# A change to a kernel

A Trainium2 kernel in raw Bass. Each change is traced through the code before it is run; then its result is given, and at the end why.

## The inputs

From the reference program:

~~~python
kernel_name = 'mk_conv_preact_d1_conv_nchw256_r2_ec796a'
_drawn_inputs = setup_inputs
def setup_inputs(seed: int=0):
    np.random.seed(seed)
    _w = jnp.asarray
    def _rec_inputs():
        import jax
        import jax.numpy as jnp
        _gk = jax.random.key(seed)
        x = -0.0002928 + 1 * jax.random.normal(jax.random.fold_in(_gk, 1), (4, 128, 32, 32), jnp.float32)
        return x
    x = _rec_inputs()
    def _L0_conv_setup():
        import jax, jax.numpy as jnp
        import numpy as np
        THRESHOLD = 10.0
        K = 24
        EPS = 1e-09
        BN_EPS = 1e-05
        key = jax.random.key(seed)
        k0, k1, k2, k3 = jax.random.split(key, 4)
        B, C, H, W = (4, 128, 32, 32)
        x = jax.random.normal(k0, (B, C, H, W), jnp.float32)
        fc_w = jax.random.normal(k1, (C, C), jnp.float32) * (1.0 / np.sqrt(C))
        fc_b = jax.random.normal(k2, (C,), jnp.float32) * 0.01
        dist_w = jax.random.normal(k3, (32, C), jnp.float32) * (1.0 / np.sqrt(C))
        bn_gamma = jnp.ones((C,), jnp.float32)
        bn_beta = jnp.zeros((C,), jnp.float32)
        return {'x': x, 'fc_w': fc_w, 'fc_b': fc_b, 'dist_w': dist_w, 'bn_gamma': bn_gamma, 'bn_beta': bn_beta}
    _L0_conv_all = _L0_conv_setup()
    _L0_conv_in = {k: v for k, v in _L0_conv_all.items() if k in ('fc_w', 'fc_b', 'dist_w', 'bn_gamma', 'bn_beta')}
    del _L0_conv_all
    return {'x': x, 'L0_conv_fc_w': _L0_conv_in['fc_w'], 'L0_conv_fc_b': _L0_conv_in['fc_b'], 'L0_conv_dist_w': _L0_conv_in['dist_w'], 'L0_conv_bn_gamma': _L0_conv_in['bn_gamma'], 'L0_conv_bn_beta': _L0_conv_in['bn_beta']}
def setup_inputs(seed=0):
    import zlib
    import numpy as np
    out = dict(_drawn_inputs(seed))
    spreads = {'L0_conv_bn_gamma': (1.0, 0.2), 'L0_conv_bn_beta': (0.0, 0.1)}
    factors = {}
    for name, (base, spread) in spreads.items():
        noise = np.random.default_rng([zlib.crc32(name.encode()), seed]).standard_normal(out[name].shape)
        drawn = base * np.exp(spread * noise) if base else spread * noise
        out[name] = jnp.asarray(drawn.astype(out[name].dtype))
    for name, factor in factors.items():
        out[name] = (out[name] * factor).astype(out[name].dtype)
    return out
~~~

## The kernel

This version passes the check below. Parts that the changes do not touch are left out, as marked.

~~~python
from contextlib import ExitStack
import concourse.bass as bass
from concourse import mybir
from concourse.alu_op_type import AluOpType as ALU
import numpy as np
ACT = mybir.ActivationFunctionType
AX = mybir.AxisListType
F32 = mybir.dt.float32
BF16 = mybir.dt.bfloat16
F32R = mybir.dt.float32r
I32 = mybir.dt.int32
P = 128
B, C, N, E = 4, 128, 1024, 32
TILES = N // P
ALL = B * TILES
HALF = N // 2
TH = TILES // 2
PIECES = 3
T_PIECES = 2
NEAREST = 24
CHUNK = 64
CHUNKS = N // CHUNK
GROUP = 4
GN_EPS, BN_EPS, DEG_EPS = 1e-5, 1e-5, 1e-9
assert GN_EPS == BN_EPS
KEYS = 8
HS = TILES
THRS = 4
FLAGS = 4
XBUFS = 3
AHEAD = 4
SCALE_STEP = 3
EMB_STEPS = {0: 1, 5: 2, 10: 3}
X_MIDDLE = {1: (0, 1), 4: (1, 0), 5: (1, 1), 10: (2, 0), 12: (2, 1), 20: (3, 0), 21: (3, 1)}
X_LOW = {2: (0, 1), 4: (1, 0), 5: (1, 1), 11: (2, 0), 13: (2, 1), 20: (3, 0), 21: (3, 1)}
WIDEN_STEPS = {6: (0, 1), 7: (2, 3), 8: (4, 5), 10: (6,), 11: (7,)}
X_STEPS = {3: [(1, 0)], 4: [(1, 1)], 8: [(2, 0)], 9: [(2, 1)], 18: [(3, 0), (3, 1)]}
T_BLOCKS = HALF // (C + 1)
T_BANKS = -(-TILES // T_BLOCKS)
ROWS = E + 2
SECOND = P // 2
LAST_IN = -float(np.nextafter(np.float32(100), np.float32(200))) / 2
FIRST_OUT = -float(np.nextafter(np.float32(-2 * LAST_IN), np.float32(200))) / 2
UNDER = 2 * P - 0.5
UNDER_LAST = P - 0.5
UNDER_BITS = int(np.float32(UNDER).view(np.int32))
UNDER_LAST_BITS = int(np.float32(UNDER_LAST).view(np.int32))
STEEP = 2.0 ** 80
KEY_SCALE = float(np.nextafter(np.float32(1), np.float32(0))) * STEEP
SELF_NOISE = 2.0 ** -11
SELF_MOST = 49.0
LOWEST = -3.0e38
HIGHEST = -1.0e-20
C_GROUP, C_IDENT, C_SQ, C_LR = 0, P, 2 * P, 3 * P
C_ONE = C_LR + 4
C_END = C_ONE + 1
def constants():
    c = np.zeros((P, C_END), np.float32)
    c[:, C_GROUP:C_GROUP + P] = np.kron(np.eye(P // GROUP), np.full((GROUP, GROUP), 1.0 / GROUP))
    c[:, C_IDENT:C_IDENT + P] = np.eye(P)
    c[:, C_ONE] = 1.0
    for row in (0, SECOND):
        for copy in (0, SECOND):
            c[row:row + E, C_SQ + copy + E:C_SQ + copy + E + 2] = -0.5
        c[row:row + E, C_LR] = c[row:row + E, C_LR + 2] = 1.0
        c[row + E, C_LR + 1] = c[row + E + 1, C_LR] = 1.0
        c[row + E, C_LR + 2] = c[row + E + 1, C_LR + 3] = 1.0
    return c
def halves():
    return [(h, slice(h * HALF, (h + 1) * HALF)) for h in range(2)]
def build(nc, x, fc_wT, fc_b, dist_wide, gamma, beta, const, norm_rows, inv_rows, out):
    ctx = ExitStack()
    with ctx:
        def sb(name, shape, dt=F32):
            return ctx.enter_context(nc.sbuf_tensor(name, shape, dt))
        def ps(name, shape, dt=F32):
            return ctx.enter_context(nc.psum_tensor(name, shape, dt))
        def sem(name):
            return ctx.enter_context(nc.semaphore(name))
# ... lines 80 to 82 left out
        cst = sb("cst", [P, C_END])
# ... lines 84 to 86 left out
        bias = sb("bias", [P, 1])
# ... lines 88 to 96 left out
        minus_half = sb("minus_half", [P, 2])
        warm = sb("warm", [P, 1])
        filler = sb("filler", [P, HALF], BF16)
        esq = sb("esq", [P, HALF])
        left = sb("left", [P, 2, N])
        right = sb("right", [P, 2, HALF])
        nsq = sb("nsq", [P, B, TILES])
# ... lines 104 to 108 left out
        key = sb("key", [P, KEYS, N])
# ... lines 110 to 118 left out
        H = sb("H", [P, HS, N], BF16)
        HT = sb("HT", [P, TILES, TILES, P], BF16)
# ... lines 121 to 132 left out
        pg = ps("pg", [P, 2, HALF])
        pt = ps("pt", [P, T_BANKS, HALF])
        po = ps("po", [P, 2, HALF])
        misc = ps("misc", [P, HALF])
        names = ("const_in d_in w_in x_in0 x_in1 x_in23 out_done setup ones_cols gstat gmean gdm gvar gsd gscale "
                 "xn0_ready xn_ready filled drained po_filled po_drained e_sq n_filled l_made r_made norm_out "
                 "x_hi x_res x_mid "
                 "x_lo limited signed marked flagged flag_read noise_made key_used h_ready h_used t_scaled t_hi "
                 "t_lo widened widened_last gvar_in bn_var rdv_ready rdv_out dvb_in spread dvb_made o_ready o_used y_ready step slow_step stats_done bn_sd "
                 "bn_affine silu_done summed filler_set").split()
        s = {n: sem("s_" + n) for n in names}
        norm_in = [sem(f"s_norm_in{b}") for b in range(B)]
        ht_in = [sem(f"s_ht_in{t}") for t in range(TILES)]
        def x_cols(b, t, q, wide=C):
            at = q * C + (q > 0)
            return xp[:, b % XBUFS, t, at:at + wide]
        T_GROUPS = [[(0, 3), (3, 1)], [(4, 2), (6, 2)]]
        def flag_at(g):
            row = g % FLAGS * (P // FLAGS)
            return misc[row:row + 1, 0:1]
        def least_at(g):
            row = g % FLAGS * (P // FLAGS)
            return least[row:row + 1, 0:1]
        g_sums = [misc, misc, pt[:, 0, :]]
        block = ctx.enter_context(nc.Block())
        first_pairs = [("key", 0, t) for t in range(AHEAD)]
        def pairs_of_step(b, t):
            got = []
            k = b * TILES + t + AHEAD
            if k < ALL:
                got.append(("key", k // TILES, k % TILES))
            if (B - 1, 0) in X_STEPS.get(b * TILES + t, []):
                got.append(("x", B - 1, 0))
            return got
        pair = {f: p for p, f in enumerate(first_pairs + [f for b in range(B) for t in range(TILES)
                                                           for f in pairs_of_step(b, t)])}
        po_pair = {("emb", 0): 0, ("x", 0): 1, ("emb", 1): 2, ("x", 1): 3, ("emb", 2): 4, ("x", 2): 5, ("emb", 3): 6}
        def x_bank(b, h):
            return (po if ("x", b) in po_pair else pg)[:, h, :]
        GATHER = {(b, t): (b - 1, n) for b in range(1, B)
                  for t, n in ((4, 8), (5, 8), (6, 8), (7, 8))[:3 if b == B - 1 else 4]}
        GATHER.update({(B - 1, 4): (B - 2, 12), (B - 1, 5): (B - 2, 12)})
        GROUPS = [(a, a + 1) for a in range(0, ALL - 6, 2)] + [(a,) for a in range(ALL - 6, ALL)]
        LEAD = {g[0]: i for i, g in enumerate(GROUPS)}
        TAIL_OF = {g[-1]: i for i, g in enumerate(GROUPS)}
        RELEASE = {k: [] for k in range(ALL + 1)}
# ... lines 179 to 181 left out
        SCATTER = {k: [] for k in range(ALL)}
# ... lines 183 to 188 left out
        WIDEN = {k: [] for k in range(ALL)}
# ... lines 190 to 194 left out
        def parts(b):
            return [(0, HALF), (HALF, 3 * HALF // 2), (3 * HALF // 2, N)] if b == B - 1 else [(0, HALF), (HALF, N)]
        def out_bank(b, i):
            a, z = parts(b)[i]
            return (pt if b == B - 1 else po)[:, i, 0:z - a]
        SILUS = [(b, a, z) for b in range(B) for a, z in ([(0, HALF), (HALF, N)] if b == 0 else
                                                          parts(b) if b == B - 1 else [(0, N)])]
        SUMS = [(b, a, z) for b in range(B) for a, z in parts(b)]
        def silus_before(b, z):
            return 1 + [sb == b and sa < z <= sz for sb, sa, sz in SILUS].index(True)
        @block.sync
        def _(sp):
            sp.dma_start(x_sb[:, 0, 0:HALF], x[0, :, 0:HALF]).then_inc(s["x_in0"], 16)
            sp.dma_start(cst[:, :], const).then_inc(s["const_in"], 16)
            sp.wait_ge(s["x_in0"], 32)
            sp.dma_start(x_sb[:, 1, :], x[1]).then_inc(s["x_in1"], 16)
            sp.dma_start(x_sb[:, 2:B, :], x[2:B].rearrange("b c n -> c b n")).then_inc(s["x_in23"], 16)
            def norms_out(b):
                sp.wait_ge(s["r_made"], b + 1)
                sp.dma_start(norm_rows[b, :].rearrange("(h n) -> h n", h=2),
                             right[E:SECOND + E + 1:SECOND, b % 2, :]).then_inc(s["norm_out"], 16)
            def norms_in(b):
                sp.wait_ge(s["norm_out"], 16 * (b + 1))
                sp.dma_start(nsq[:, b, :], norm_rows[b, :].rearrange("(t p) -> p t", p=P),
                             allow_slow_non_contiguous=True).then_inc(norm_in[b], 16)
            def inverse_out(b):
                sp.wait_ge(s["rdv_ready"], b + 1)
                sp.dma_start(inv_rows[b, :].rearrange("(t p) -> p t", p=P), rdv[:, b, :],
                             allow_slow_non_contiguous=True).then_inc(s["rdv_out"], 16)
            def inverse_in(b):
                if b > 1:
                    sp.wait_ge(s["o_used"], 2 * (b - 1))
                sp.wait_ge(s["rdv_out"], 16 * (b + 1))
                sp.dma_start(dvb[:, b % 2, :], inv_rows[b:b + 1, :].to_broadcast([P, N])).then_inc(s["dvb_in"], 16)
            def transpose(b, t):
                k = b * TILES + t
                if b > 0:
                    sp.wait_ge(s["widened"], k - TILES + 1)
                sp.wait_ge(s["h_ready"], k + 1)
                sp.dma_start_transpose(HT[:, t, :, :], H[:, k % HS, :]).then_inc(ht_in[t], 16)
            norms_out(0)
            norms_in(0)
            norms_out(1)
            norms_in(1)
            for b in range(B):
                for t in range(TILES):
                    transpose(b, t)
                    if b > 0 and t == 0:
                        inverse_in(b - 1)
                    for step, image in EMB_STEPS.items():
                        if image > 1 and b * TILES + t == step - 1:
                            norms_out(image)
                        if image > 1 and b * TILES + t == step:
                            norms_in(image)
                    if t == TILES - 1 and b < B - 1:
                        inverse_out(b)
            for i, (b, a, z) in enumerate(SUMS):
                sp.wait_ge(s["summed"], i + 1)
                sp.dma_start(out[b, :, a:z], y[:, b, a:z]).then_inc(s["out_done"], 16)
            sp.wait_ge(s["out_done"], 16 * len(SUMS))
        @block.tensor
        def _(pe):
            ident = cst[:, C_IDENT:C_IDENT + P]
            group = cst[:, C_GROUP:C_GROUP + P]
            sqsum = cst[:, C_SQ:C_SQ + P]
            def group_means(k, a, z):
                pe.wait_ge(s["gstat"], k + 1)
                pe.matmul(g_sums[k][:, 0:z - a], group, gn_mv[:, a:z, 0], start=True, stop=True).then_inc(s["gmean"], 1)
            def group_variances(k, a, z):
                pe.wait_ge(s["gdm"], k + 1)
                pe.matmul(g_sums[k][:, B:B + z - a], group, gn_q[:, a:z], start=True, stop=True).then_inc(s["gvar"], 1)
            def bank_free(p, h):
                if p > 0:
                    pe.wait_ge(s["drained"], 2 * (p - 1) + h + 1)
            def po_free(item, h):
                if po_pair[item] > 0:
                    pe.wait_ge(s["po_drained"], 2 * (po_pair[item] - 1) + h + 1)
            def embed(b):
                pe.wait_ge(s["d_in"], 16)
                if b > 0:
                    pe.wait_ge(s["xn_ready"], b)
                else:
                    pe.wait_ge(s["xn0_ready"], 2)
                for h in range(2):
                    po_free(("emb", b), h)
                    for row, half in ((0, h), (SECOND, 1 - h)):
                        rows = slice(row, row + SECOND)
                        mm = pe.matmul(po[rows, h, :], dW[:, rows], xn[:, b, half * HALF:(half + 1) * HALF], start=True,
                                       stop=False, skip_group_check=True)
                    mm.then_inc(s["po_filled"], 1)
            def norms(b):
                pe.wait_ge(s["e_sq"], b + 1)
                for h in range(2):
                    for row, half in ((0, h), (SECOND, 1 - h)):
                        rows = slice(row, row + SECOND)
                        src = slice(half * SECOND, half * SECOND + E)
                        mm = pe.matmul(po[rows, h, :], sqsum[src, rows], esq[src, :], start=False, stop=True,
                                       skip_group_check=True)
                    mm.then_inc(s["n_filled"], 1)
            def fill_x(b, h):
                if b == 0:
                    pe.wait_ge(s["w_in"], 16 * 4)
                if ("x", b) in po_pair:
                    po_free(("x", b), h)
                else:
                    bank_free(pair["x", b, 0], h)
                for i in range(TH):
                    n = h * HALF + i * P
                    mm = pe.matmul(x_bank(b, h)[:, i * C:(i + 1) * C], xn[:, b, n:n + P], wT[:, :], start=True, stop=True,
                                   skip_group_check=True)
                mm.then_inc(s["po_filled" if ("x", b) in po_pair else "filled"], 1)
            def fill_key(b, t):
                p = pair["key", b, t]
                if t == 0:
                    pe.wait_ge(s["r_made"], b + 1)
                    pe.wait_ge(s["l_made"], 2 * b + 2)
                for h in range(2):
                    bank_free(p, h)
                    rows = slice(h * SECOND, (h + 1) * SECOND)
                    at = (t * P + h * HALF) % N
                    pe.matmul(pg[:, h, :], left[rows, b % 2, at:at + P], right[rows, b % 2, :],
                              start=True, stop=True).then_inc(s["filled"], 1)
            def flag(k):
                pe.wait_ge(s["marked"], k + 1)
                if k in LEAD and LEAD[k] >= FLAGS:
                    pe.wait_ge(s["flag_read"], LEAD[k] - FLAGS + 1)
                g = LEAD[k] if k in LEAD else LEAD[k - 1]
                pe.matmul(flag_at(g), marks[:, k % THRS:k % THRS + 1], one_b[:, :], start=k in LEAD,
                          stop=k in TAIL_OF, skip_group_check=True).then_inc(s["flagged"], 1)
            def scatter(k):
                b, t = divmod(k, TILES)
                if t == 0:
                    pe.wait_ge(s["x_lo"], 2 * (b + 1))
                    if b == 0:
                        pe.wait_ge(s["ones_cols"], 1)
                        pe.wait_ge(s["gvar_in"], 1)
                    if b > 0:
                        pe.wait_ge(s["t_scaled"], 2 * b)
                pe.wait_ge(s["h_ready"], k + 1)
                for j in range(TILES):
                    lhs = H[:, k % HS, j * P:(j + 1) * P]
                    at = j % T_BLOCKS * (C + 1)
                    for q in range(PIECES):
                        wide = C + 1 if q == 0 else C
                        mm = pe.matmul(pt[:, j // T_BLOCKS, at:at + wide], lhs, x_cols(b, t, q, wide),
                                       start=(t == 0 and j % T_BLOCKS == 0 and q == 0),
                                       stop=(t == TILES - 1 and q == PIECES - 1), skip_group_check=True)
                mm.then_inc(s["h_used"], 1)
            gathered = [0] * B
            def gather(b, n):
                for i in range(gathered[b], gathered[b] + n):
# ... lines 346 to 357 left out
                    if part == 0 and j % TH == 0:
                        pe.wait_ge(s[("t_hi", "t_lo")[q]], 2 * b + j // TH + 1)
                    mm = pe.matmul(out_bank(b, part), tp[:, q, j * C:(j + 1) * C], wide[:, h, j, a - h * HALF:z - h * HALF],
                                   start=(j == 0 and q == 0), stop=(j == TILES - 1 and q == T_PIECES - 1),
                                   skip_group_check=True)
                    if q == T_PIECES - 1 and j == TILES - 1:
                        mm.then_inc(s["o_ready"], 1)
                gathered[b] += n
            def spread_inverse(b):
                pe.wait_ge(s["rdv_ready"], b + 1)
                for h in range(2):
                    pe.wait_ge(s["drained"], 2 * (len(pair) - 1) + h + 1)
                    for i in range(TH):
                        t = h * TH + i
                        mm = pe.matmul(pg[:, h, i * P:(i + 1) * P], rdv[:, b, t:t + 1].to_broadcast([P, P]), ident,
                                       start=True, stop=True, skip_group_check=True)
                    mm.then_inc(s["spread"], 1)
            def keep_busy(n):
                for i in range(n):
                    pe.matmul(pt[:, 1, :], filler[:, 0:P], filler[:, :], start=True, stop=True,
                              skip_group_check=True)
# ... lines 379 to 383 left out
            group_variances(0, 0, 1)
            keep_busy(4)
            embed(0)
            norms(0)
            group_means(1, 1, 2)
            keep_busy(3)
            fill_key(0, 0)
# ... lines 391 to 398 left out
            for b in range(B):
                for t in range(TILES):
                    k = b * TILES + t
                    if k + AHEAD < ALL:
                        fill_key((k + AHEAD) // TILES, (k + AHEAD) % TILES)
                    early = k >= ALL - 3
                    if early:
                        flag(k - 1)
                    for kk in SCATTER[k]:
                        scatter(kk)
                    if k in EMB_STEPS:
                        embed(EMB_STEPS[k])
                    if k - 1 in EMB_STEPS:
                        norms(EMB_STEPS[k - 1])
                    for bb, h in X_STEPS.get(k, []):
                        fill_x(bb, h)
                    if k == 1:
# ... lines 416 to 429 left out
        def _(act):
            act.dma_start(x_sb[:, 0, HALF:N], x[0, :, HALF:N]).then_inc(s["x_in0"], 16)
            act.dma_start(dW[:, :], dist_wide).then_inc(s["d_in"], 16)
            act.dma_start(wT[:, :], fc_wT).then_inc(s["w_in"], 16)
            act.dma_start(bias[:, :], fc_b).then_inc(s["w_in"], 16)
            act.dma_start(gb[:, 0:1], gamma).then_inc(s["w_in"], 16)
            act.dma_start(gb[:, 1:2], beta).then_inc(s["w_in"], 16)
            act.wait_ge(s["setup"], 1)
            act.activation(warm[:, :], eps_col[:, :], ACT.Sqrt)
            def group_sd(k, a, z):
                act.wait_ge(s["gvar"], k + 1)
                act.activation(gn_sd[:, a:z], g_sums[k][:, B:B + z - a], ACT.Sqrt, bias=eps_col[:, :]).then_inc(s["gsd"], 1)
            def squares(b):
                act.wait_ge(s["po_filled"], 2 * po_pair["emb", b] + 1)
                act.activation(esq[:, :], po[:, 0, :], ACT.Square).then_inc(s["e_sq"], 1)
            def copy_left(b, h):
                act.wait_ge(s["n_filled"], 2 * b + h + 1)
                act.activation(left[:, b % 2, h * HALF:(h + 1) * HALF], po[:, h, :], ACT.Identity,
                               scale=cst[:, C_LR:C_LR + 1], bias=cst[:, C_LR + 1:C_LR + 2]).then_inc(s["l_made"], 1)
            def copy_right(b):
                if b > 1:
                    act.wait_ge(s["norm_out"], 16 * (b - 1))
                act.activation(right[:, b % 2, :], po[:, 0, :], ACT.Identity, scale=cst[:, C_LR + 2:C_LR + 3],
                               bias=cst[:, C_LR + 3:C_LR + 4]).then_inc(s["r_made"], 1)
            def operands(b, h):
                copy_left(b, h)
                if h == 0:
                    copy_right(b)
                    act.wait_ge(s["r_made"], b + 1)
                act.wait_ge(s["l_made"], 2 * b + h + 1)
                act.sem_inc(s["po_drained"], 1)
            def first_operands():
                copy_left(0, 1)
                act.wait_ge(s["r_made"], 1)
                copy_left(0, 0)
                act.wait_ge(s["l_made"], 2)
                for h in range(2):
                    act.sem_inc(s["po_drained"], 1)
            def drain_x(b, h):
                cols = slice(h * HALF, (h + 1) * HALF)
                if ("x", b) in po_pair:
                    act.wait_ge(s["po_filled"], 2 * po_pair["x", b] + h + 1)
                else:
                    act.wait_ge(s["filled"], 2 * pair["x", b, 0] + h + 1)
                if b > 0:
                    act.wait_ge(s["x_lo"], 2 * (b - 1) + h + 1)
                if b >= XBUFS:
                    act.wait_ge(s["h_used"], TILES * (b - XBUFS + 1))
                act.activation(x32[:, cols], x_bank(b, h), ACT.Copy).then_inc(s["x_hi"], 1)
                act.wait_ge(s["x_hi"], 4 * b + 2 * h + 1)
                act.sem_inc(s["po_drained" if ("x", b) in po_pair else "drained"], 1)
                act.activation(x_cols(b, slice(h * TH, (h + 1) * TH), 0),
                               x32[:, cols].rearrange("p (t c) -> p t c", c=C), ACT.Copy).then_inc(s["x_hi"], 1)
            def drain_key(b, t):
                p = pair["key", b, t]
                k = b * TILES + t
                for h, cols in halves():
                    act.wait_ge(s["filled"], 2 * p + h + 1)
                    if h == 0 and k >= KEYS:
                        act.wait_ge(s["key_used"], k - KEYS + 1)
                    act.activation(key[:, k % KEYS, cols], pg[:, h, :], ACT.Copy).then_inc(s["drained"], 1)
            def adjacency(k):
                b, t = divmod(k, TILES)
                act.wait_ge(s["limited"], k + 1)
                if k >= HS:
                    act.wait_ge(s["h_used"], k - HS + 1)
                    act.wait_ge(ht_in[k % HS], 16 * (k // HS))
                act.activation(H[:, k % HS, :], key[:, k % KEYS, :], ACT.Sigmoid, scale=KEY_SCALE,
                               bias=bound[:, k % THRS:k % THRS + 1], accum_out=cs[:, b, t:t + 1]).then_inc(s["signed"], 1)
            def mark(k):
                b, t = divmod(k, TILES)
                act.wait_ge(s["signed"], k + 1)
                if k == 0:
                    act.wait_ge(s["setup"], 5)
                if k >= THRS:
                    act.wait_ge(s["flagged"], k - THRS + 1)
                act.activation(marks[:, k % THRS:k % THRS + 1], cs[:, b, t:t + 1], ACT.Sigmoid, scale=-STEEP,
                               bias=most[:, :]).then_inc(s["marked"], 1)
            def t_high(b):
                if b > 0:
                    act.wait_ge(s["o_ready"], 2 * b)
                for h, cols in halves():
                    act.wait_ge(s["t_scaled"], 2 * b + h + 1)
                    act.activation(tp[:, 0, cols], t32[:, cols], ACT.Copy).then_inc(s["t_hi"], 1)
            def widen_last():
                act.wait_ge(ht_in[TILES - 1], 16 * B)
                act.activation(wide[:, 1, TH:TILES, HALF - P:HALF], HT[:, TILES - 1, TH:TILES, :], ACT.Copy)\
                    .then_inc(s["widened_last"], 1)
            def spread_copy(b):
                for h, cols in halves():
                    act.wait_ge(s["spread"], h + 1)
                    act.activation(dvb[:, b % 2, cols], pg[:, h, :], ACT.Copy).then_inc(s["dvb_made"], 1)
            group_sd(0, 0, 1)
            squares(0)
            first_operands()
            drain_key(0, 0)
            group_sd(1, 1, 2)
# ... lines 527 to 532 left out
            for b in range(B):
                for t in range(TILES):
# ... lines 535 to 540 left out
                        t_high(b - 1)
                    if k + AHEAD < ALL:
                        drain_key((k + AHEAD) // TILES, (k + AHEAD) % TILES)
                    if k > 0:
                        mark(k - 1)
                    if k in EMB_STEPS:
                        squares(EMB_STEPS[k])
                    if k - 1 in EMB_STEPS:
                        operands(EMB_STEPS[k - 1], 0)
                    for bb, h in X_STEPS.get(k, []):
                        drain_x(bb, h)
            adjacency(ALL - 1)
            mark(ALL - 1)
# ... lines 554 to 558 left out
            for b, a, z in SILUS:
                act.activation(y[:, b, a:z], y[:, b, a:z], ACT.Silu, scale=bn_s[:, 2:3],
                               bias=bn_s[:, 3:4]).then_inc(s["silu_done"], 1)
        @block.gpsimd
        def _(pool):
# ... lines 564 to 569 left out
            def normalise(b):
                pool.tensor_scalar(xn[:, b, :], x_sb[:, b, :], gn_nm[:, b:b + 1], gn_rs[:, b:b + 1],
                                   ALU.add, ALU.mult).then_inc(s["xn_ready"], 1)
            def x_tiles(a, h):
                return a[:, h * HALF:(h + 1) * HALF].rearrange("p (t c) -> p t c", c=C)
            def x_piece(b, h, q):
                return x_cols(b, slice(h * TH, (h + 1) * TH), q)
            def x_middle(b, h):
                pool.wait_ge(s["x_hi"], 4 * b + 2 * h + 2)
                pool.tensor_tensor(x_tiles(xr32, h), x_tiles(x32, h), x_piece(b, h, 0), ALU.subtract)\
                    .then_inc(s["x_res"], 1)
                pool.wait_ge(s["x_res"], 2 * b + h + 1)
                pool.tensor_copy(x_piece(b, h, 1), x_tiles(xr32, h)).then_inc(s["x_mid"], 1)
            def x_low(b, h):
                pool.wait_ge(s["x_mid"], 2 * b + h + 1)
                pool.tensor_tensor(x_piece(b, h, 2), x_tiles(xr32, h), x_piece(b, h, 1), ALU.subtract)\
                    .then_inc(s["x_lo"], 1)
            def t_low(b):
                for h, cols in halves():
                    pool.wait_ge(s["t_hi"], 2 * b + h + 1)
                    pool.tensor_tensor(tp[:, 1, cols], t32[:, cols], tp[:, 0, cols].bitcast(F32), ALU.subtract)\
                        .then_inc(s["t_lo"], 1)
            def widen(k):
                b, t = divmod(k, TILES)
                pool.wait_ge(ht_in[t], 16 * (b + 1))
                if b > 0 and t % TH == 0:
                    pool.wait_ge(s["o_ready"], 2 * (b - 1) + t // TH + 1)
                pool.tensor_copy(wide[:, t // TH, :, t % TH * P:(t % TH + 1) * P], HT[:, t, :, :]).then_inc(s["widened"], 1)
            def widen_last():
                pool.wait_ge(ht_in[TILES - 1], 16 * B)
                pool.tensor_copy(wide[:, 1, 0:TH, HALF - P:HALF], HT[:, TILES - 1, 0:TH, :]).then_inc(s["widened_last"], 1)
            def residual(b, h):
                pool.wait_ge(s["o_used"], 2 * b + h + 1)
                pool.tensor_tensor(y[:, b, h * HALF:(h + 1) * HALF], prod[:, h, :], xn[:, b, h * HALF:(h + 1) * HALF],
                                   ALU.add).then_inc(s["y_ready"], 1)
            def group_inverse():
                pool.wait_ge(s["gvar_in"], 1)
                pool.wait_ge(s["setup"], 2)
                pool.tensor_tensor(gn_rs[:, 2:B], gn_sd[:, 2:B], minus_half[:, :], ALU.pow).then_inc(s["gscale"], 1)
            def self_noise(b):
                pool.wait_ge(norm_in[b], 16)
                if b > 0:
                    pool.wait_ge(s["noise_made"], 3 * b)
                pool.tensor_scalar(vast[:, :], nsq[:, b, :], -SELF_MOST / SELF_NOISE, LOWEST, ALU.is_lt, ALU.mult)\
                    .then_inc(s["noise_made"], 1)
                pool.tensor_scalar(noise[:, b, :], nsq[:, b, :], SELF_NOISE, HIGHEST, ALU.mult, ALU.min)\
                    .then_inc(s["noise_made"], 1)
                pool.wait_ge(s["noise_made"], 3 * b + 2)
                pool.tensor_tensor(noise[:, b, :], noise[:, b, :], vast[:, :], ALU.add).then_inc(s["noise_made"], 1)
            self_noise(0)
            pool.wait_ge(s["gscale"], 2)
# ... lines 621 to 624 left out
            pool.wait_ge(s["const_in"], 16)
            pool.tensor_copy(ident_b[:, :], cst[:, C_IDENT:C_IDENT + P]).then_inc(s["setup"], 1)
            for b in range(B):
                for t in range(TILES):
# ... lines 629 to 655 left out
        def _(dve):
            chain = [0]
            def signal(ins):
                chain[0] += 1
                ins.then_inc(s["step"], 1)
                return chain[0]
            def link(ins):
                dve.wait_ge(s["step"], signal(ins))
            def group_stats(a, z):
                for b in range(a, z):
                    for h in range(2):
                        ins = dve.bn_stats(gn_stats[:, b, h, :], x_sb[:, b, h * HALF:(h + 1) * HALF])
                return signal(ins)
            def group_moments(a, z):
                for b in range(a, z):
                    ins = dve.bn_aggr(gn_mv[:, b, :], gn_stats[:, b, :, :])
                ins.then_inc(s["gstat"], 1)
            def group_scale(k, a, z):
                dve.wait_ge(s["gmean"], k + 1)
                moved = signal(dve.tensor_tensor(gn_dm[:, a:z], gn_mv[:, a:z, 0], g_sums[k][:, 0:z - a], ALU.subtract))
                signal(dve.tensor_scalar(gn_nm[:, a:z], g_sums[k][:, 0:z - a], -1.0, None, ALU.mult))
                dve.wait_ge(s["step"], moved)
                for b in range(a, z):
                    ins = dve.scalar_tensor_tensor(gn_q[:, b:b + 1], gn_dm[:, b:b + 1], gn_dm[:, b:b + 1],
                                                   gn_mv[:, b:b + 1, 1], ALU.mult, ALU.add)
                ins.then_inc(s["gdm"], 1)
            def group_inverse(k, a, z):
                dve.wait_ge(s["gsd"], k + 1)
                dve.reciprocal(gn_rs[:, a:z], gn_sd[:, a:z]).then_inc(s["gscale"], 1)
# ... lines 685 to 694 left out
                def ahead(first, end):
                    if k + 1 < ALL:
                        candidates(k + 1, range(first, end))
# ... lines 698 to 716 left out
            def limit(k):
                b, t = divmod(k, TILES)
                if t == 0:
                    dve.wait_ge(s["noise_made"], 3 * (b + 1))
                if k >= THRS:
                    dve.wait_ge(s["signed"], k - THRS + 1)
                dve.tensor_scalar(bound[:, k % THRS:k % THRS + 1], top[:, k % THRS, 2, 7:8], noise[:, b, t:t + 1], -STEEP,
                                  ALU.min, ALU.mult).then_inc(s["limited"], 1)
            def read_flag(g):
                i = LEAD[g[0]]
                dve.wait_ge(s["flagged"], g[-1] + 1)
                dve.tensor_copy(least_at(i), flag_at(i)).then_inc(s["flag_read"], 1)
# ... lines 729 to 743 left out
                def then(ins):
                    steps[0] += 1
                    ins.then_inc(s["slow_step"], 1)
                    dve.wait_ge(s["slow_step"], steps[0])
# ... lines 748 to 777 left out
            def split_last_t(b):
                for h, cols in halves():
                    dve.wait_ge(s["t_hi"], 2 * b + h + 1)
                    dve.tensor_tensor(tp[:, 1, cols], t32[:, cols], tp[:, 0, cols].bitcast(F32), ALU.subtract)\
                        .then_inc(s["t_lo"], 1)
            def invert_dv(b):
                link(dve.tensor_scalar(rdv[:, b, :], cs[:, b, :], DEG_EPS, None, ALU.max))
                dve.reciprocal(rdv[:, b, :], rdv[:, b, :]).then_inc(s["rdv_ready"], 1)
# ... lines 786 to 797 left out
            def y_stats(b, h):
                dve.wait_ge(s["y_ready"], 2 * b + h + 1)
                return dve.bn_stats(bn_st[:, 2 * b + h, :], y[:, b, h * HALF:(h + 1) * HALF])
            dve.memset(xp[:, :, :, C:C + 1], 1.0).then_inc(s["ones_cols"], 1)
            dve.wait_ge(s["x_in0"], 32)
            dve.wait_ge(s["step"], group_stats(0, 1))
            group_moments(0, 1)
            group_scale(0, 0, 1)
            group_inverse(0, 0, 1)
            dve.wait_ge(s["gscale"], 1)
            for h, cols in halves():
                dve.tensor_scalar(xn[:, 0, cols], x_sb[:, 0, cols], gn_nm[:, 0:1], gn_rs[:, 0:1], ALU.add, ALU.mult)\
                    .then_inc(s["xn0_ready"], 1)
            dve.wait_ge(s["x_in1"], 16)
            dve.wait_ge(s["step"], group_stats(1, 2))
            group_moments(1, 2)
            dve.wait_ge(s["n_filled"], 1)
            dve.tensor_scalar(right[:, 0, :], po[:, 0, :], cst[:, C_LR + 2:C_LR + 3], cst[:, C_LR + 3:C_LR + 4],
                              ALU.mult, ALU.add).then_inc(s["r_made"], 1)
            group_scale(1, 1, 2)
            dve.wait_ge(s["x_in23"], 16)
            group_stats(2, 3)
            group_inverse(1, 1, 2)
            candidates(0, range(CHUNKS))
            dve.wait_ge(s["step"], group_stats(3, B))
            group_moments(2, B)
            for b in range(B):
                for t in range(TILES):
# ... lines 826 to 829 left out
                    if k == 2:
                        dve.wait_ge(s["gvar"], 3)
                        dve.tensor_scalar(gn_sd[:, 2:B], g_sums[2][:, B:B + 2], GN_EPS, None, ALU.add).then_inc(s["gvar_in"], 1)
                    for g in RELEASE[k]:
                        release(g)
# ... lines 835 to 862 left out
            dve.wait_ge(s["stats_done"], 1)
            dve.tensor_scalar(bn_s[:, 0:1], bn_mv[:, 1:2], BN_EPS, None, ALU.add).then_inc(s["bn_var"], 1)
            link(dve.tensor_tensor(centre[:, 0:1], bn_mv[:, 0:1], bias[:, :], ALU.add))
            link(dve.tensor_tensor(centre[:, 1:2], bias[:, :], centre[:, 0:1], ALU.subtract))
            link(dve.tensor_tensor(centre[:, 0:1], centre[:, 1:2], gb[:, 0:1], ALU.mult))
            dve.wait_ge(s["bn_sd"], 1)
            dve.tensor_tensor(bn_s[:, 2:3], bn_s[:, 1:2], gb[:, 0:1], ALU.mult).then_inc(s["bn_affine"], 1)
            dve.scalar_tensor_tensor(bn_s[:, 3:4], centre[:, 0:1], bn_s[:, 1:2], gb[:, 1:2], ALU.mult, ALU.add)\
                .then_inc(s["bn_affine"], 1)
            for b, a, z in SUMS:
                dve.wait_ge(s["silu_done"], silus_before(b, z))
                dve.tensor_tensor(y[:, b, a:z], y[:, b, a:z], x_sb[:, b, a:z], ALU.add).then_inc(s["summed"], 1)
def kernel(x, L0_conv_fc_w, L0_conv_fc_b, L0_conv_dist_w, L0_conv_bn_gamma, L0_conv_bn_beta):
    import concourse.bacc as bacc
    from concourse.bass_utils import run_bass_kernel_spmd
    dist_wide = np.zeros((C, P), np.float32)
    dist_wide[:, 0:E] = np.transpose(L0_conv_dist_w)
    dist_wide[:, SECOND:SECOND + E] = np.transpose(L0_conv_dist_w)
    arrays = {
        "x": np.ascontiguousarray(x).reshape(B, C, N),
        "fc_wT": np.ascontiguousarray(np.transpose(L0_conv_fc_w)),
# ... lines 884 to 890 left out
    args = [nc.dram_tensor(k, a.shape, mybir.dt.from_np(a.dtype), kind="ExternalInput").ap()
            for k, a in arrays.items()]
    out = nc.dram_tensor("out", (B, C, N), F32, kind="ExternalOutput").ap()
    norm_rows = nc.dram_tensor("norm_rows", (B, N), F32, kind="Internal").ap()
    inv_rows = nc.dram_tensor("inv_rows", (B, N), F32, kind="Internal").ap()
    build(nc, *args, norm_rows, inv_rows, out)
    r = run_bass_kernel_spmd(nc, [arrays], core_ids=[0])
    return r.results[0]["out"].reshape(B, C, 32, 32)
~~~

## The check

Each version is built for the chip and then run in the instruction-level simulator with its race detector on. The run must end, and the outputs must be finite and agree with the reference within bounds. A version can fail by a data race, a semaphore race, a deadlock, NaN or inf, wrong values, a read of memory that it has not written, or a refusal by the build. The simulator fills memory that was never written with NaN and refuses most reads of bytes that still belong to an earlier tile.

## Change 1, to the kernel above

~~~diff
--- before.py
+++ after.py
@@ -37,7 +37,6 @@
 X_STEPS = {3: [(1, 0)], 4: [(1, 1)], 8: [(2, 0)], 9: [(2, 1)], 18: [(3, 0), (3, 1)]}
 T_BLOCKS = HALF // (C + 1)
 T_BANKS = -(-TILES // T_BLOCKS)
-ROWS = E + 2
 SECOND = P // 2
 LAST_IN = -float(np.nextafter(np.float32(100), np.float32(200))) / 2
 FIRST_OUT = -float(np.nextafter(np.float32(-2 * LAST_IN), np.float32(200))) / 2
@@ -51,24 +50,20 @@
 SELF_MOST = 49.0
 LOWEST = -3.0e38
 HIGHEST = -1.0e-20
-C_GROUP, C_IDENT, C_SQ, C_LR = 0, P, 2 * P, 3 * P
-C_ONE = C_LR + 4
-C_END = C_ONE + 1
+C_GROUP, C_IDENT, C_LR = 0, P, 2 * P
+C_END = C_LR + 4
 def constants():
     c = np.zeros((P, C_END), np.float32)
     c[:, C_GROUP:C_GROUP + P] = np.kron(np.eye(P // GROUP), np.full((GROUP, GROUP), 1.0 / GROUP))
     c[:, C_IDENT:C_IDENT + P] = np.eye(P)
-    c[:, C_ONE] = 1.0
     for row in (0, SECOND):
-        for copy in (0, SECOND):
-            c[row:row + E, C_SQ + copy + E:C_SQ + copy + E + 2] = -0.5
-        c[row:row + E, C_LR] = c[row:row + E, C_LR + 2] = 1.0
-        c[row + E, C_LR + 1] = c[row + E + 1, C_LR] = 1.0
-        c[row + E, C_LR + 2] = c[row + E + 1, C_LR + 3] = 1.0
+        c[row:row + E, C_LR] = 1.0
+        c[row + E:row + 2 * E, C_LR + 1] = -0.5
+        c[row + E:row + 2 * E, C_LR + 2 + row // SECOND] = -0.5
     return c
 def halves():
     return [(h, slice(h * HALF, (h + 1) * HALF)) for h in range(2)]
-def build(nc, x, fc_wT, fc_b, dist_wide, gamma, beta, const, norm_rows, inv_rows, out):
+def build(nc, x, fc_wT, fc_b, dist_wide, gamma, beta, const, inv_rows, out):
     ctx = ExitStack()
     with ctx:
         def sb(name, shape, dt=F32):
@@ -97,7 +92,6 @@
         minus_half = sb("minus_half", [P, 2])
         warm = sb("warm", [P, 1])
         filler = sb("filler", [P, HALF], BF16)
-        esq = sb("esq", [P, HALF])
         left = sb("left", [P, 2, N])
         right = sb("right", [P, 2, HALF])
         nsq = sb("nsq", [P, B, TILES])
@@ -135,13 +129,12 @@
         po = ps("po", [P, 2, HALF])
         misc = ps("misc", [P, HALF])
         names = ("const_in d_in w_in x_in0 x_in1 x_in23 out_done setup ones_cols gstat gmean gdm gvar gsd gscale "
-                 "xn0_ready xn_ready filled drained po_filled po_drained e_sq n_filled l_made r_made norm_out "
+                 "xn0_ready xn_ready filled drained po_filled po_drained l_made r_made norms_summed norms_made "
                  "x_hi x_res x_mid "
                  "x_lo limited signed marked flagged flag_read noise_made key_used h_ready h_used t_scaled t_hi "
                  "t_lo widened widened_last gvar_in bn_var rdv_ready rdv_out dvb_in spread dvb_made o_ready o_used y_ready step slow_step stats_done bn_sd "
                  "bn_affine silu_done summed filler_set").split()
         s = {n: sem("s_" + n) for n in names}
-        norm_in = [sem(f"s_norm_in{b}") for b in range(B)]
         ht_in = [sem(f"s_ht_in{t}") for t in range(TILES)]
         def x_cols(b, t, q, wide=C):
             at = q * C + (q > 0)
@@ -153,6 +146,10 @@
         def least_at(g):
             row = g % FLAGS * (P // FLAGS)
             return least[row:row + 1, 0:1]
+        def norms_at(b):
+            return (pg[:, 0, :] if b > 0 else pt[:, 2, :])[:, 0:TILES]
+        def rights(b):
+            return 4 + 3 * b
         g_sums = [misc, misc, pt[:, 0, :]]
         block = ctx.enter_context(nc.Block())
         first_pairs = [("key", 0, t) for t in range(AHEAD)]
@@ -161,6 +158,8 @@
             k = b * TILES + t + AHEAD
             if k < ALL:
                 got.append(("key", k // TILES, k % TILES))
+            if b * TILES + t - 2 in EMB_STEPS:
+                got.append(("norm", EMB_STEPS[b * TILES + t - 2], 0))
             if (B - 1, 0) in X_STEPS.get(b * TILES + t, []):
                 got.append(("x", B - 1, 0))
             return got
@@ -209,14 +208,6 @@
             sp.wait_ge(s["x_in0"], 32)
             sp.dma_start(x_sb[:, 1, :], x[1]).then_inc(s["x_in1"], 16)
             sp.dma_start(x_sb[:, 2:B, :], x[2:B].rearrange("b c n -> c b n")).then_inc(s["x_in23"], 16)
-            def norms_out(b):
-                sp.wait_ge(s["r_made"], b + 1)
-                sp.dma_start(norm_rows[b, :].rearrange("(h n) -> h n", h=2),
-                             right[E:SECOND + E + 1:SECOND, b % 2, :]).then_inc(s["norm_out"], 16)
-            def norms_in(b):
-                sp.wait_ge(s["norm_out"], 16 * (b + 1))
-                sp.dma_start(nsq[:, b, :], norm_rows[b, :].rearrange("(t p) -> p t", p=P),
-                             allow_slow_non_contiguous=True).then_inc(norm_in[b], 16)
             def inverse_out(b):
                 sp.wait_ge(s["rdv_ready"], b + 1)
                 sp.dma_start(inv_rows[b, :].rearrange("(t p) -> p t", p=P), rdv[:, b, :],
@@ -232,20 +223,11 @@
                     sp.wait_ge(s["widened"], k - TILES + 1)
                 sp.wait_ge(s["h_ready"], k + 1)
                 sp.dma_start_transpose(HT[:, t, :, :], H[:, k % HS, :]).then_inc(ht_in[t], 16)
-            norms_out(0)
-            norms_in(0)
-            norms_out(1)
-            norms_in(1)
             for b in range(B):
                 for t in range(TILES):
                     transpose(b, t)
                     if b > 0 and t == 0:
                         inverse_in(b - 1)
-                    for step, image in EMB_STEPS.items():
-                        if image > 1 and b * TILES + t == step - 1:
-                            norms_out(image)
-                        if image > 1 and b * TILES + t == step:
-                            norms_in(image)
                     if t == TILES - 1 and b < B - 1:
                         inverse_out(b)
             for i, (b, a, z) in enumerate(SUMS):
@@ -256,7 +238,6 @@
         def _(pe):
             ident = cst[:, C_IDENT:C_IDENT + P]
             group = cst[:, C_GROUP:C_GROUP + P]
-            sqsum = cst[:, C_SQ:C_SQ + P]
             def group_means(k, a, z):
                 pe.wait_ge(s["gstat"], k + 1)
                 pe.matmul(g_sums[k][:, 0:z - a], group, gn_mv[:, a:z, 0], start=True, stop=True).then_inc(s["gmean"], 1)
@@ -282,15 +263,18 @@
                         mm = pe.matmul(po[rows, h, :], dW[:, rows], xn[:, b, half * HALF:(half + 1) * HALF], start=True,
                                        stop=False, skip_group_check=True)
                     mm.then_inc(s["po_filled"], 1)
-            def norms(b):
-                pe.wait_ge(s["e_sq"], b + 1)
-                for h in range(2):
-                    for row, half in ((0, h), (SECOND, 1 - h)):
-                        rows = slice(row, row + SECOND)
-                        src = slice(half * SECOND, half * SECOND + E)
-                        mm = pe.matmul(po[rows, h, :], sqsum[src, rows], esq[src, :], start=False, stop=True,
-                                       skip_group_check=True)
-                    mm.then_inc(s["n_filled"], 1)
+            def row_norms(b):
+                pe.wait_ge(s["r_made"], rights(b))
+                if b > 0:
+                    for h in range(2):
+                        bank_free(pair["norm", b, 0], h)
+                for t in range(TILES):
+                    half = C_LR + 2 + t // TH
+                    mm = pe.matmul(norms_at(b)[:, t:t + 1], right[:, b % 2, t % TH * P:(t % TH + 1) * P],
+                                   cst[:, half:half + 1], start=True, stop=True, skip_group_check=True)
+                mm.then_inc(s["norms_summed"], 1)
+                if b > 0:
+                    pe.sem_inc(s["filled"], 2)
             def fill_x(b, h):
                 if b == 0:
                     pe.wait_ge(s["w_in"], 16 * 4)
@@ -306,7 +290,7 @@
             def fill_key(b, t):
                 p = pair["key", b, t]
                 if t == 0:
-                    pe.wait_ge(s["r_made"], b + 1)
+                    pe.wait_ge(s["r_made"], rights(b))
                     pe.wait_ge(s["l_made"], 2 * b + 2)
                 for h in range(2):
                     bank_free(p, h)
@@ -384,7 +368,7 @@
             group_variances(0, 0, 1)
             keep_busy(4)
             embed(0)
-            norms(0)
+            row_norms(0)
             group_means(1, 1, 2)
             keep_busy(3)
             fill_key(0, 0)
@@ -401,6 +385,8 @@
                     k = b * TILES + t
                     if k + AHEAD < ALL:
                         fill_key((k + AHEAD) // TILES, (k + AHEAD) % TILES)
+                    if k - 2 in EMB_STEPS:
+                        row_norms(EMB_STEPS[k - 2])
                     early = k >= ALL - 3
                     if early:
                         flag(k - 1)
@@ -408,8 +394,6 @@
                         scatter(kk)
                     if k in EMB_STEPS:
                         embed(EMB_STEPS[k])
-                    if k - 1 in EMB_STEPS:
-                        norms(EMB_STEPS[k - 1])
                     for bb, h in X_STEPS.get(k, []):
                         fill_x(bb, h)
                     if k == 1:
@@ -439,29 +423,40 @@
             def group_sd(k, a, z):
                 act.wait_ge(s["gvar"], k + 1)
                 act.activation(gn_sd[:, a:z], g_sums[k][:, B:B + z - a], ACT.Sqrt, bias=eps_col[:, :]).then_inc(s["gsd"], 1)
-            def squares(b):
-                act.wait_ge(s["po_filled"], 2 * po_pair["emb", b] + 1)
-                act.activation(esq[:, :], po[:, 0, :], ACT.Square).then_inc(s["e_sq"], 1)
             def copy_left(b, h):
-                act.wait_ge(s["n_filled"], 2 * b + h + 1)
+                act.wait_ge(s["po_filled"], 2 * po_pair["emb", b] + h + 1)
+                if b > 1:
+                    act.wait_ge(s["filled"], 2 * pair["key", b - 2, TILES - 1] + 2)
                 act.activation(left[:, b % 2, h * HALF:(h + 1) * HALF], po[:, h, :], ACT.Identity,
                                scale=cst[:, C_LR:C_LR + 1], bias=cst[:, C_LR + 1:C_LR + 2]).then_inc(s["l_made"], 1)
-            def copy_right(b):
+            def squares(b):
+                for row in (E, SECOND + E):
+                    act.activation(right[row:row + E, b % 2, :], po[row:row + E, 0, :], ACT.Square).then_inc(s["r_made"], 1)
+            def make_right(b):
+                act.wait_ge(s["po_filled"], 2 * po_pair["emb", b] + 1)
                 if b > 1:
-                    act.wait_ge(s["norm_out"], 16 * (b - 1))
-                act.activation(right[:, b % 2, :], po[:, 0, :], ACT.Identity, scale=cst[:, C_LR + 2:C_LR + 3],
-                               bias=cst[:, C_LR + 3:C_LR + 4]).then_inc(s["r_made"], 1)
+                    act.wait_ge(s["filled"], 2 * pair["key", b - 2, TILES - 1] + 2)
+                act.activation(right[:, b % 2, :], po[:, 0, :], ACT.Copy).then_inc(s["r_made"], 1)
+                act.wait_ge(s["r_made"], rights(b) - 2)
+                squares(b)
             def operands(b, h):
                 copy_left(b, h)
                 if h == 0:
-                    copy_right(b)
-                    act.wait_ge(s["r_made"], b + 1)
+                    act.wait_ge(s["r_made"], rights(b))
                 act.wait_ge(s["l_made"], 2 * b + h + 1)
                 act.sem_inc(s["po_drained"], 1)
+            def copy_norms(b):
+                act.wait_ge(s["norms_summed"], b + 1)
+                act.activation(nsq[:, b, :], norms_at(b), ACT.Copy).then_inc(s["norms_made"], 1)
+                if b > 0:
+                    act.wait_ge(s["norms_made"], b + 1)
+                    act.sem_inc(s["drained"], 2)
             def first_operands():
-                copy_left(0, 1)
-                act.wait_ge(s["r_made"], 1)
+                act.wait_ge(s["po_filled"], 1)
+                squares(0)
+                act.wait_ge(s["r_made"], 4)
                 copy_left(0, 0)
+                copy_norms(0)
                 act.wait_ge(s["l_made"], 2)
                 for h in range(2):
                     act.sem_inc(s["po_drained"], 1)
@@ -487,7 +482,10 @@
                     act.wait_ge(s["filled"], 2 * p + h + 1)
                     if h == 0 and k >= KEYS:
                         act.wait_ge(s["key_used"], k - KEYS + 1)
-                    act.activation(key[:, k % KEYS, cols], pg[:, h, :], ACT.Copy).then_inc(s["drained"], 1)
+                    if h == 0 and t == 0:
+                        act.wait_ge(s["norms_made"], b + 1)
+                    act.activation(key[:, k % KEYS, cols], pg[:, h, :], ACT.Identity, bias=nsq[:, b, t:t + 1])\
+                        .then_inc(s["drained"], 1)
             def adjacency(k):
                 b, t = divmod(k, TILES)
                 act.wait_ge(s["limited"], k + 1)
@@ -520,7 +518,6 @@
                     act.wait_ge(s["spread"], h + 1)
                     act.activation(dvb[:, b % 2, cols], pg[:, h, :], ACT.Copy).then_inc(s["dvb_made"], 1)
             group_sd(0, 0, 1)
-            squares(0)
             first_operands()
             drain_key(0, 0)
             group_sd(1, 1, 2)
@@ -541,10 +538,12 @@
                         t_high(b - 1)
                     if k + AHEAD < ALL:
                         drain_key((k + AHEAD) // TILES, (k + AHEAD) % TILES)
+                    if k - 2 in EMB_STEPS:
+                        copy_norms(EMB_STEPS[k - 2])
                     if k > 0:
                         mark(k - 1)
                     if k in EMB_STEPS:
-                        squares(EMB_STEPS[k])
+                        make_right(EMB_STEPS[k])
                     if k - 1 in EMB_STEPS:
                         operands(EMB_STEPS[k - 1], 0)
                     for bb, h in X_STEPS.get(k, []):
@@ -607,7 +606,7 @@
                 pool.wait_ge(s["setup"], 2)
                 pool.tensor_tensor(gn_rs[:, 2:B], gn_sd[:, 2:B], minus_half[:, :], ALU.pow).then_inc(s["gscale"], 1)
             def self_noise(b):
-                pool.wait_ge(norm_in[b], 16)
+                pool.wait_ge(s["norms_made"], b + 1)
                 if b > 0:
                     pool.wait_ge(s["noise_made"], 3 * b)
                 pool.tensor_scalar(vast[:, :], nsq[:, b, :], -SELF_MOST / SELF_NOISE, LOWEST, ALU.is_lt, ALU.mult)\
@@ -811,9 +810,12 @@
             dve.wait_ge(s["x_in1"], 16)
             dve.wait_ge(s["step"], group_stats(1, 2))
             group_moments(1, 2)
-            dve.wait_ge(s["n_filled"], 1)
-            dve.tensor_scalar(right[:, 0, :], po[:, 0, :], cst[:, C_LR + 2:C_LR + 3], cst[:, C_LR + 3:C_LR + 4],
-                              ALU.mult, ALU.add).then_inc(s["r_made"], 1)
+            dve.wait_ge(s["po_filled"], 1)
+            for row in (0, SECOND):
+                dve.tensor_copy(right[row:row + E, 0, :], po[row:row + E, 0, :]).then_inc(s["r_made"], 1)
+            dve.wait_ge(s["po_filled"], 2)
+            dve.tensor_scalar(left[:, 0, HALF:N], po[:, 1, :], cst[:, C_LR:C_LR + 1], cst[:, C_LR + 1:C_LR + 2],
+                              ALU.mult, ALU.add).then_inc(s["l_made"], 1)
             group_scale(1, 1, 2)
             dve.wait_ge(s["x_in23"], 16)
             group_stats(2, 3)
@@ -876,8 +878,8 @@
     import concourse.bacc as bacc
     from concourse.bass_utils import run_bass_kernel_spmd
     dist_wide = np.zeros((C, P), np.float32)
-    dist_wide[:, 0:E] = np.transpose(L0_conv_dist_w)
-    dist_wide[:, SECOND:SECOND + E] = np.transpose(L0_conv_dist_w)
+    for row in range(0, P, E):
+        dist_wide[:, row:row + E] = np.transpose(L0_conv_dist_w)
     arrays = {
         "x": np.ascontiguousarray(x).reshape(B, C, N),
         "fc_wT": np.ascontiguousarray(np.transpose(L0_conv_fc_w)),
@@ -891,8 +893,7 @@
     args = [nc.dram_tensor(k, a.shape, mybir.dt.from_np(a.dtype), kind="ExternalInput").ap()
             for k, a in arrays.items()]
     out = nc.dram_tensor("out", (B, C, N), F32, kind="ExternalOutput").ap()
-    norm_rows = nc.dram_tensor("norm_rows", (B, N), F32, kind="Internal").ap()
     inv_rows = nc.dram_tensor("inv_rows", (B, N), F32, kind="Internal").ap()
-    build(nc, *args, norm_rows, inv_rows, out)
+    build(nc, *args, inv_rows, out)
     r = run_bass_kernel_spmd(nc, [arrays], core_ids=[0])
     return r.results[0]["out"].reshape(B, C, 32, 32)
~~~

### Trace

1. Hunks in order.
- Constants: `ROWS`, `C_SQ`, `C_ONE` go. `C_LR` columns 0/1 become scale and bias for left; columns 2/3 hold -0.5 for each half's norm sum.
- Buffers and semaphores: `esq`, `norm_rows`, `norm_in`, `e_sq`, `n_filled`, `norm_out` go; `norms_summed`, `norms_made` come.
- `norms_at`: `pt` bank 2 for image 0, `pg` bank 0 otherwise. `rights(b)=4+3b`. A ("norm",b,0) pair is numbered.
- SP: the norm DMAs go.
- PE: `norms` becomes `row_norms`; `fill_key` waits on `rights(b)`.
- ACT: `copy_left`, `squares`, `make_right`, `copy_norms`, `first_operands`, bias in `drain_key`.
- Pool: `self_noise` waits on `norms_made`.
- DVE: writes half of `right` and one half of `left` for image 0.
- Host: `dist_wide` holds four copies.

2. Algebra. Each 64-row block of `po` holds e twice. Left is scale 1 on the first 32 rows and 0·e-0.5 on the next 32. Right is e, then e². The 64-row contraction gives e_i·e_j-0.5|e_j|². `drain_key` adds `nsq[:, b, t:t+1]`. In `row_norms`, t=0..3 uses column C_LR+2 (-0.5 on rows 32..63, half 0) and t=4..7 uses C_LR+3 (rows 96..127, half 1). Output [128,1] is -0.5|e_i|² for i=t·128+p, the old layout and sign of `nsq`. Values hold to fp32 rounding.

3. Is `right` fully written for image 0? DVE copies rows 0:32 and 64:96; ACT squares write 32:64 and 96:128. That is four increments, and `rights(0)=4` needs all of them. ACT increments again only after its own wait for 4, so no later increment can stand in. Image 1: the Copy makes 5, `rights(1)-2=5` is awaited, and the two squares then overwrite their rows, giving 7.

4. Do DVE and ACT collide on `po` bank 0? Their reads can overlap in time, but on quadrants 0,2 against 1,3. The Trainium skill's PSUM page says different quadrants of one bank run clean. ACT's full-height `copy_left(0,0)` follows `act.wait_ge(s["r_made"], 4)`, past both DVE copies. DVE's left half reads bank 1, after `po_filled` 2, while ACT is on bank 0. Partition starts 0/32/64/96 with 32 rows are quadrant-aligned.

5. Is `po` reused too soon? `first_operands` increments `po_drained` only after `r_made` 4 and `l_made` 2, covering ACT's and DVE's reads. For b>0 `operands(b,0)` waits `rights(b)`. The open group (`stop=False`) was read mid-group before too; later writers use `start=True` and `skip_group_check=True`. The PSUM page says `last_mm` has no observable effect.

6. `pt` bank 2. T_BLOCKS=3 and T_BANKS=3, so index 2 exists. `keep_busy` uses bank 1 and `g_sums[2]` bank 0. Can `scatter(0)` overwrite the norms early? Its `h_ready` derives from key 0, and `drain_key(0,0)` waits `norms_made` 1. The thresholding chain between is left out in part, but `adjacency(0)` itself comes after `copy_norms(0)` on ACT. Eight start=True matmuls on distinct columns each clear bits only, not data.

7. `pg` pair accounting. EMB_STEPS 0,5,10 place norms at k=2,7,12. PE order is key, norm, x; `pairs_of_step` lists the same. ACT drains key, then norms. At k=2, `row_norms(1)` waits both banks of the preceding pair (key 6) drained.
`pe.sem_inc(s["filled"], 2)` may fire before the norm matmuls complete; does anybody trust it for data? ACT reads on `norms_summed`, attached to the last matmul. Next pair's `filled` threshold still needs its own key matmul, which needs `drained`, which ACT raises only after `norms_made`. Preceding `filled` and `drained` increments have all landed, since PE waited on `drained`, which ACT raises for the preceding key only after its waits on `filled`. Counts and order agree, and `len(pair)` grows consistently for `spread_inverse`.

8. Write-after-read on `left`/`right`. Image 2 at k=5 waits `filled` through key 7, made at PE step 3. Image 3's `make_right` at ACT step 10 waits for key 15, made at PE step 11: a cycle? PE step 11 opens with `fill_key(15)`, needing key 14 drained, done earlier in ACT step 10. What remains of PE step 10 is `embed(3)`, whose `po` was drained by `drain_x(2,1)` at step 9, and a flag that the trailing `mark(ALL - 1)` suggests is flag(9), marked before `make_right`. Scatters there need earlier releases. No cycle shows. That wait also covers `row_norms(1)`, earlier in PE order.

9. Does PE blocking in `row_norms` close a cycle at k=12? ACT must first do `adjacency(11)`, needing `h_used` 4, and possibly `t_high(0)`, needing `scatter(7)`. `SCATTER` and the `t_high` step are left out; a scatter(7) placed in PE step 12 together with a `t_high` before ACT's step-12 drain would stall. Printed lines do not show that.

10. Removed waits. `n_filled` also carried `const_in` to ACT and DVE; `po_filled` carries it too, because PE has used `group` from `cst` in `group_variances(0, 0, 1)` before `embed(0)`. Pool's wait was on an SP DMA after transpose 10; `norms_made` arrives sooner. Prelude: PE `row_norms(0)` needs DVE's copies, which precede DVE's wait for `gmean` 2, so no cycle.

11. Left-out uses of deleted names (`C_ONE`, `ROWS`) cannot be seen. The diff edits every printed use, and unprinted lines are unchanged.

12. No fault found. The riskiest access is the `pg` bank-0 norm write between keys, closed by `bank_free(pair["norm", b, 0], h)` and `act.sem_inc(s["drained"], 2)` after `norms_made`. Next come the quadrant-split reads of step 4 and the unseen schedule of step 9. The forecast is a pass.

Verdict before the run: it passes the check (chance of passing: 82 in 100).

### Result

The version passed the check.

## Why change 1 passed

A near version failed with a data race:

~~~text
PsumBankConflict: PSUM bank conflict (core 0): PE WRITE(misc) and the earlier PE WRITE(misc) both use PSUM bank 7, partitions 0-31, and nothing orders them: the earlier instruction is PE instruction #28 and engine PE is only synchronized with PE instructions through #22. PSUM collision: two Tensor Engine matmuls from different row tiles (stationary operands at SBUF partitions 32 and 96, tiling mode 32x128) write the same PSUM bank quadrant (partitions 0-127 and 0-127) without ordering. The PE array runs different row tiles of one tiling mode concurrently; on trn2 this is NRT error 1004 (PSUM_COLLISION) at 4 or more fp32 columns per matmul and silently wrong sums at 1-2 columns.
[cut]
~~~

From that version to this one (the hunks that bear on the fault; 6 others are left out):

~~~diff
--- before.py
+++ after.py
@@ -52,5 +52,5 @@
 HIGHEST = -1.0e-20
 C_GROUP, C_IDENT, C_LR = 0, P, 2 * P
-C_END = C_LR + 2
+C_END = C_LR + 4
 def constants():
     c = np.zeros((P, C_END), np.float32)
@@ -60,4 +60,5 @@
         c[row:row + E, C_LR] = 1.0
         c[row + E:row + 2 * E, C_LR + 1] = -0.5
+        c[row + E:row + 2 * E, C_LR + 2 + row // SECOND] = -0.5
     return c
 def halves():
@@ -147,6 +148,5 @@
             return least[row:row + 1, 0:1]
         def norms_at(b):
-            at = 2 * TILES + b % 2 * TILES
-            return misc[:, at:at + TILES]
+            return (pg[:, 0, :] if b > 0 else pt[:, 2, :])[:, 0:TILES]
         def rights(b):
             return 4 + 3 * b
@@ -264,11 +266,14 @@
             def row_norms(b):
                 pe.wait_ge(s["r_made"], rights(b))
-                if b > 1:
-                    pe.wait_ge(s["norms_made"], b - 1)
+                if b > 0:
+                    for h in range(2):
+                        bank_free(pair["norm", b, 0], h)
                 for t in range(TILES):
-                    rows = slice(t // TH * SECOND + E, t // TH * SECOND + 2 * E)
-                    mm = pe.matmul(norms_at(b)[:, t:t + 1], right[rows, b % 2, t % TH * P:(t % TH + 1) * P],
-                                   cst[rows, C_LR + 1:C_LR + 2], start=True, stop=True, skip_group_check=True)
+                    half = C_LR + 2 + t // TH
+                    mm = pe.matmul(norms_at(b)[:, t:t + 1], right[:, b % 2, t % TH * P:(t % TH + 1) * P],
+                                   cst[:, half:half + 1], start=True, stop=True, skip_group_check=True)
                 mm.then_inc(s["norms_summed"], 1)
+                if b > 0:
+                    pe.sem_inc(s["filled"], 2)
             def fill_x(b, h):
                 if b == 0:
~~~

The place that could most easily have broken is `row_norms`, whose eight matmuls write neighbouring columns of one PSUM bank. The near version took `rows = slice(t // TH * SECOND + E, ...)` for both operands. So t=0..3 contracted SBUF partitions 32 to 63 and t=4..7 contracted 96 to 127, all into `misc`.

The message names exactly that: two PE writes to bank 7, with stationary operands at partitions 32 and 96 in 32x128 mode, unordered. The pair is likely one matmul with t below 4 and one from 4 up, the last below being instruction #28 if neighbours met.

The passing lines use `right[:, b % 2, ...]` and `cst[:, half:half + 1]`: all 128 partitions, hence one row tile. Selecting the half moved into data, through `c[row + E:row + 2 * E, C_LR + 2 + row // SECOND] = -0.5` with zeros elsewhere. Both the message and the Trainium skill's PSUM page state the rule: different row tiles of one tiling mode must not write one bank quadrant at the same time, and software must order them.

The banks also changed, to `pt` bank 2 and `pg` bank 0. That alone would have left both row tiles in one bank (not run). `bank_free` and the `filled`/`drained` increments keep the new `pg` use ordered.

On a chip. No chip run of this version is shown, and a pass in the simulator leaves that open.

The trace in hindsight. The forecast was right. Steps 2 and 7 carry most of it: step 2 recounts the norms to t=0..3 on column C_LR+2 and t=4..7 on C_LR+3, and step 7 closes the `pg` reuse. The trace never asked which row tiles the eight matmuls occupy, so the property that separates this version from the near one, full-height operands, went unnamed; step 12 gave the `pg` write as the riskiest instead. Step 9 rested on the left-out `SCATTER` and `t_high` placement, step 8 guessed which flag runs in PE step 10, and step 11 could not see all uses of deleted names. The pass settles those three doubts for the simulator.

To carry over. When a change adds matmuls that contract partial partition ranges into one PSUM bank, check whether their operands start in different row tiles. A full-height contraction with zeros in the constant operand keeps them in one.
